# A change to a kernel

A Trainium2 kernel in Tile. Each change is traced through the code before it is run; then its result is given, and at the end why.

## The kernel

This version passes the check below.

~~~python
from contextlib import ExitStack
import concourse.bass as bass
import concourse.tile as tile
from concourse import mybir
from concourse.masks import make_identity
from concourse._compat import with_exitstack
F32 = mybir.dt.float32
I32 = mybir.dt.int32
AF = mybir.ActivationFunctionType
ALU = mybir.AluOpType
AX = mybir.AxisListType
PSUM = bass.MemoryType.PSUM
P = 128
S = 512
D = 256
H = 16
DH = 16
FF = 768
NT = S // P
NC = D // P
NF = FF // P
HALF = 32
NG = 4
WIN = P + 2 * HALF
W = NG + WIN
KC = W // 2
STARTS = [min(max(P * t - HALF, 0), S - WIN) for t in range(NT)]
SCALE = 0.25
DEQUANT = 1.0 / 127.0
EPS = 1e-5
MASKED = -1.0e30
C_PAR = 0
C_HEAD = C_PAR + 2
C_PERM = C_HEAD + 8
C_COS = C_PERM + P
C_SIN = C_COS + S
C_MASK = C_SIN + S
C_ALL = C_MASK + NT * W
G_MASK = 0
G_DIAG = G_MASK + NT * W
G_SEL = G_DIAG + D
G_ALL = G_SEL + NG
U = 64
NU = S // U
KP = HALF + S + HALF
SCORES = "scores"
SCORES_SLOT = 2.6
B_SLOTS = 89.0
A_WORK = 50.0
F_WORK = 31.0
SWAP = [i ^ 1 for i in range(32)]
@with_exitstack
def kernel_body(
    ctx: ExitStack,
    tc: tile.TileContext,
    x: bass.AP,
    wq: bass.AP,
    wk: bass.AP,
    wv: bass.AP,
    wo: bass.AP,
    bqk: bass.AP,
    bv: bass.AP,
    bo: bass.AP,
    wqkv: bass.AP,
    wout: bass.AP,
    bout: bass.AP,
    w_gate: bass.AP,
    w_up: bass.AP,
    w_down: bass.AP,
    c_all: bass.AP,
    c_glob: bass.AP,
    c_spread: bass.AP,
    out: bass.AP,
):
    nc = tc.nc
    B = x.shape[0]
    const = ctx.enter_context(tc.tile_pool(name="const", bufs=1))
    xpool = ctx.enter_context(tc.tile_pool(name="xpool", bufs=4))
    w1 = ctx.enter_context(tc.tile_pool(name="w1", bufs=1))
    w2 = ctx.enter_context(tc.tile_pool(name="w2", bufs=2))
    w3 = ctx.enter_context(tc.tile_pool(name="w3", bufs=3))
    ps_s = ctx.enter_context(tc.tile_pool(name="ps_s", bufs=1, space=PSUM))
    ps_y = ctx.enter_context(tc.tile_pool(name="ps_y", bufs=1, space=PSUM))
    ps_u = ctx.enter_context(tc.tile_pool(name="ps_u", bufs=3, space=PSUM))
    def load_x(b):
        t = xpool.tile([P, NT, D], F32, tag="x", name=f"x_{b}")
        nc.sync.dma_start(t, x[b].rearrange("(t p) d -> p t d", p=P))
        return t
    x_next = load_x(0)
    ident = const.tile([P, P], F32, tag="ident", name="ident")
    make_identity(nc, ident)
    masks = const.tile([P, C_PERM], F32, tag="masks", name="masks")
    nc.scalar.dma_start(masks, c_all[:, 0:C_PERM])
    perm = w1.tile([P, P], F32, tag="db", name="perm")
    nc.scalar.dma_start(perm, c_all[:, C_PERM : C_PERM + P])
    cos = const.tile([P, S], F32, tag="cos", name="cos")
    nc.scalar.dma_start(cos, c_all[:, C_COS : C_COS + S])
    sins = const.tile([P, S], F32, tag="sins", name="sins")
    nc.scalar.dma_start(sins, c_all[:, C_SIN : C_SIN + S])
    cglob = const.tile([H * NG, G_ALL - G_DIAG], F32, tag="cglob", name="cglob")
    nc.scalar.dma_start(cglob, c_glob[:, G_DIAG:G_ALL])
    par_mask = masks[:, C_PAR : C_PAR + 2]
    head_mask = masks[:, C_HEAD : C_HEAD + 8]
    g_diag = cglob[:, 0:D]
    g_sel = cglob[:, D : D + NG]
    def load_w(ap, name, n=NC):
        t = const.tile([P, n, ap.shape[1]], F32, tag=name, name=name)
        nc.sync.dma_start(t, ap.rearrange("(c p) e -> p c e", p=P))
        return t
    wq_sb = load_w(wq, "wq_sb")
    wk_sb = load_w(wk, "wk_sb")
    wv_sb = load_w(wv, "wv_sb")
    wo_sb = load_w(wo, "wo_sb")
    bqk_sb = const.tile([P, 2, NC], F32, tag="bqk_sb", name="bqk_sb")
    nc.scalar.dma_start(bqk_sb, bqk)
    bv_sb = const.tile([P, NC], F32, tag="bv_sb", name="bv_sb")
    nc.scalar.dma_start(bv_sb, bv.rearrange("(c p) -> p c", p=P))
    bias_sb = {}
    for name, ap in (("bo", bo), ("bout", bout)):
        t = const.tile([P, D], F32, tag=name, name=name)
        nc.scalar.dma_start(t, ap.partition_broadcast(P))
        bias_sb[name] = t
    sign = const.tile([P, 1], F32, tag="sign", name="sign")
    nc.vector.tensor_reduce(sign, perm, AX.X, ALU.add, negate=True)
    nc.vector.tensor_scalar(sins, sins, sign, None, ALU.mult)
    mask3 = const.tile([P, 3, P], F32, tag="mask3", name="mask3")
    nc.gpsimd.memset(mask3, 0.0)
    for i in range(2):
        rows = mask3[U * i : U * i + U]
        for low in (True, False):
            nc.gpsimd.affine_select(
                out=rows,
                in_=rows,
                pattern=[[0, 3], [1 if low else -1, P]],
                compare_op=ALU.is_ge,
                fill=MASKED,
                base=0 if low else 2 * HALF,
                channel_multiplier=-1 if low else 1,
            )
    nc.gpsimd.memset(mask3[0:U, 0, 0 : HALF + NG], MASKED)
    nc.gpsimd.memset(mask3[U:P, 2, P - HALF : P], MASKED)
    def dequant(ap, name, n, by):
        raw = w1.tile([P, n, ap.shape[1]], I32, tag="ht", name=f"raw_{name}")
        nc.sync.dma_start(raw, ap.rearrange("(c p) e -> p c e", p=P))
        t = const.tile([P, n, ap.shape[1]], F32, tag=name, name=name)
        nc.vector.tensor_scalar(t, raw, by, None, ALU.mult)
        return t
    wg_sb = dequant(w_gate, "wg_sb", NC, DEQUANT)
    wu_sb = dequant(w_up, "wu_sb", NC, DEQUANT)
    wd_sb = dequant(w_down, "wd_sb", NF, 0.5 * DEQUANT)
    wqkv_sb = load_w(wqkv, "wqkv_sb")
    wout_sb = load_w(wout, "wout_sb")
    neg_half = const.tile([P, NT], F32, tag="neg_half", name="neg_half")
    nc.gpsimd.memset(neg_half, -0.5)
    va = const.tile([P, NT, H // 2, 3, DH], F32, tag="va", name="va")
    vb = const.tile([P, NT, H // 2, 3, DH], F32, tag="vb", name="vb")
    vw = [const.tile([P, NT, H // 2, 3, DH], F32, tag=f"vw{i}", name=f"vw{i}") for i in range(2)]
    kp = const.tile([P, NC, KP], F32, tag="kp", name="kp")
    for t in (va, vb, *vw, kp):
        nc.gpsimd.memset(t, 0.0)
    ps = ps_u.tile([P, S], F32, tag="u", name="ps_bo")
    for kc in range(NC):
        nc.tensor.matmul(
            ps[:, :D],
            bv_sb[:, kc : kc + 1].to_broadcast([P, P]),
            wo_sb[:, kc, :],
            start=(kc == 0),
            stop=(kc == NC - 1),
        )
    nc.vector.tensor_tensor(bias_sb["bo"], bias_sb["bo"], ps[:, :D], ALU.add)
    def normalize(xt, tag):
        stats = w2.tile([P, NT, 6], F32, tag="stats", name=f"stats_{tag}")
        mv = w2.tile([P, NT, 2], F32, tag="mv", name=f"mv_{tag}")
        for t in range(NT):
            nc.vector.bn_stats(stats[:, t, :], xt[:, t, :])
            nc.vector.bn_aggr(mv[:, t, :], stats[:, t, :])
        rstd = w2.tile([P, NT], F32, tag="rstd", name=f"rstd_{tag}")
        nc.gpsimd.tensor_scalar(rstd, mv[:, :, 1], EPS, None, ALU.add)
        nc.gpsimd.tensor_tensor(rstd, rstd, neg_half, ALU.pow)
        xn = w1.tile([P, NT, D], F32, tag="xn", name=f"xn_{tag}")
        for t in range(NT):
            nc.vector.tensor_scalar(
                xn[:, t, :],
                xt[:, t, :],
                mv[:, t, 0:1],
                rstd[:, t : t + 1],
                ALU.subtract,
                ALU.mult,
            )
        return xn
    def turned(xn, tag):
        xnt = w2.tile([P, NC, S], F32, tag="xnt", name=f"xnt_{tag}")
        for c in range(NC):
            ps = ps_u.tile([P, S], F32, tag="u", name=f"lt_{tag}_{c}")
            for t in range(NT):
                nc.tensor.transpose(
                    ps[:, t * P : (t + 1) * P], xn[:, t, c * P : (c + 1) * P], ident
                )
            if c == 0:
                nc.vector.tensor_copy(xnt[:, c, :], ps)
            else:
                nc.scalar.copy(xnt[:, c, :], ps)
        return xnt
    def add_bias(xt, name):
        nc.gpsimd.tensor_tensor(
            xt, xt, bias_sb[name].unsqueeze(1).to_broadcast([P, NT, D]), ALU.add
        )
    def project_out(xt, t, y_of, w_sb, n, tag):
        po = ps_u.tile([P, S], F32, tag="u", name=f"po_{tag}_{t}")
        for c in range(n):
            nc.tensor.matmul(
                po[:, :D], y_of(c), w_sb[:, c, :], start=(c == 0), stop=(c == n - 1)
            )
        nc.vector.tensor_tensor(xt[:, t, :], xt[:, t, :], po[:, :D], ALU.add)
    def values(dst, xnt, w_sb, lo, tag):
        for t in range(NT):
            ps = ps_u.tile([P, S], F32, tag="u", name=f"psv_{tag}_{t}")
            for kc in range(NC):
                nc.tensor.matmul(
                    ps[:, :D],
                    xnt[:, kc, t * P : (t + 1) * P],
                    w_sb[:, kc, lo : lo + D],
                    start=(kc == 0),
                    stop=(kc == NC - 1),
                )
            src = ps[:, :D].rearrange("p (g two d) -> p g two d", two=2, d=DH)
            if t % 2:
                nc.vector.tensor_copy(dst[:, t, :, 0::2, :], src)
            else:
                nc.scalar.copy(dst[:, t, :, 0::2, :], src)
            yield 0.9
    def channels(xnt, w_sb, lo, tag):
        ps = ps_u.tile([P, S], F32, tag="u", name=f"psc_{tag}")
        for kc in range(NC):
            nc.tensor.matmul(
                ps, w_sb[:, kc, lo : lo + P], xnt[:, kc, :], start=(kc == 0), stop=(kc == NC - 1)
            )
        return ps
    def by_channel(rden, n, pool, tag, name):
        rdc = pool.tile([P, n, H, DH], F32, tag=tag, name=name)
        nc.gpsimd.tensor_copy(rdc, rden.unsqueeze(3).to_broadcast([P, n, H, DH]))
        return rdc.rearrange("p n h d -> p n (h d)")
    def split_heads(dst, src, oc):
        for par in range(2):
            nc.vector.tensor_scalar(
                dst[:, par, oc, :], src, par_mask[:, par : par + 1], None, ALU.mult
            )
    def window_attention(b, xt, xnt):
        add_bias(xt, "bo")
        q = [w3.tile([P, S], F32, tag="tmp", name=f"q_{b}_{oc}") for oc in range(NC)]
        qp = w1.tile([P, 2, NC, S], F32, tag="qa", name=f"qa_{b}")
        for oc in range(NC):
            ps = channels(xnt, wk_sb, oc * P, f"ka{b}_{oc}")
            nc.scalar.activation(
                kp[:, oc, HALF : HALF + S], ps, AF.Identity, bias=bqk_sb[:, 1, oc : oc + 1]
            )
            ps = channels(xnt, wq_sb, oc * P, f"qa{b}_{oc}")
            nc.scalar.activation(q[oc], ps, AF.Identity, bias=bqk_sb[:, 0, oc : oc + 1])
            split_heads(qp, q[oc], oc)
            yield 3.6
        yield from values(va, xnt, wv_sb, 0, f"a{b}")
        nc.sync.dma_start(vw[0][HALF:P], va[0 : P - HALF])
        nc.sync.dma_start(vw[0][0:HALF, 1:NT], va[P - HALF : P, 0 : NT - 1])
        nc.sync.dma_start(vw[1][0 : P - HALF], va[HALF:P])
        nc.sync.dma_start(vw[1][P - HALF : P, 0 : NT - 1], va[0:HALF, 1:NT])
        kg = w1.tile([P, NC, 8, NG], F32, tag="kg", name=f"kg_{b}")
        for oc in range(NC):
            nc.gpsimd.tensor_tensor(
                kg[:, oc],
                kp[:, oc, HALF : HALF + NG].unsqueeze(1).to_broadcast([P, 8, NG]),
                head_mask.unsqueeze(2).to_broadcast([P, 8, NG]),
                ALU.mult,
            )
        sgp = ps_u.tile([P, NT, H * NG], F32, tag="u", name=f"sgp_{b}")
        for t in range(NT):
            for oc in range(NC):
                nc.tensor.matmul(
                    sgp[:, t, oc * 32 : oc * 32 + 32],
                    q[oc][:, t * P : (t + 1) * P],
                    kg[:, oc],
                    start=True,
                    stop=True,
                )
        sg = w1.tile([P, NT, 4, NC, 2 * NG], F32, tag="sg", name=f"sg_{b}")
        for oc in range(NC):
            nc.vector.tensor_copy(
                sg[:, :, :, oc, :],
                sgp[:, :, oc * 32 : oc * 32 + 32].rearrange("p t (j m) -> p t j m", j=4),
            )
        xg = w1.tile([P, NC, H, NG], F32, tag="xg", name=f"xg_{b}")
        nc.gpsimd.tensor_copy(xg, xnt[:, :, 0:NG].unsqueeze(2).to_broadcast([P, NC, H, NG]))
        vg_ps = ps_u.tile([P, S], F32, tag="u", name=f"vgp_{b}")
        for kc in range(NC):
            nc.tensor.matmul(
                vg_ps[: H * NG, :D],
                xg[:, kc],
                wv_sb[:, kc, :],
                start=(kc == 0),
                stop=(kc == NC - 1),
            )
        vg = w1.tile([H * NG, D], F32, tag="vg", name=f"vg_{b}")
        nc.vector.tensor_tensor(vg, vg_ps[: H * NG, :D], g_diag, ALU.mult)
        glob = global_queries(b, q)
        next(glob)
        yield 3.0
        def scores(t):
            mask = mask3[:, 0 if t == 0 else 2 if t == NT - 1 else 1, :]
            sc = w2.tile([P, 4, NC, 2, P + NG], F32, tag="sc", name=f"sc_{b}_{t}")
            flat = sc.rearrange("p j c two w -> p (j c two) w")
            small = w2.tile([P, 2, H], F32, tag="small", name=f"sm_{b}_{t}")
            rden = w2.tile([P, 1, H], F32, tag="rden_a", name=f"rda_{b}_{t}")
            kept[t] = sc, rden
            nc.vector.tensor_copy(
                flat[:, :, P:], sg[:, t].rearrange("p j c (two n) -> p (j c two) n", two=2)
            )
            ps = ps_s.tile([P, 4, NC, 2, P], F32, tag="s", name=f"sa_{b}_{t}")
            for oc in range(NC):
                for par in range(2):
                    for half in range(2):
                        for j in range(4):
                            rows = slice(32 * j, 32 * j + 32)
                            u = 2 * t + half
                            nc.tensor.matmul(
                                ps[U * half : U * half + U, j, oc, par, :],
                                qp[rows, par, oc, u * U : (u + 1) * U],
                                kp[rows, oc, u * U : u * U + P],
                                start=True,
                                stop=True,
                            )
            nc.vector.tensor_tensor(
                flat[:, :, 0:P],
                ps.rearrange("p j c two w -> p (j c two) w"),
                mask.unsqueeze(1).to_broadcast([P, H, P]),
                ALU.add,
            )
            for hs in (slice(0, H // 2), slice(H // 2, H)):
                part = flat[:, hs, :]
                nc.vector.tensor_reduce(small[:, 0, hs], part, AX.X, ALU.max, negate=True)
                nc.gpsimd.tensor_tensor(
                    part,
                    part,
                    small[:, 0, hs].unsqueeze(2).to_broadcast([P, H // 2, P + NG]),
                    ALU.add,
                )
                nc.scalar.activation(part, part, AF.Exp, scale=SCALE)
                nc.vector.tensor_reduce(small[:, 1, hs], part, AX.X, ALU.add)
            nc.vector.reciprocal(
                rden[:, 0, :].rearrange("p (c j two) -> p j c two", c=NC, j=4),
                small[:, 1, :].rearrange("p (j c two) -> p j c two", c=NC, j=4),
            )
        def weighted(t, at_last=None):
            sc, rden = kept.pop(t)
            pg_ps = ps_u.tile([P, S], F32, tag="u", name=f"pgp_{b}_{t}")
            pq = w2.tile([P, H * NG], F32, tag="pq", name=f"pq_{b}_{t}")
            for oc in range(NC):
                nc.gpsimd.tensor_copy(
                    pq[:, oc * 32 : oc * 32 + 32].rearrange("p (j two n) -> p j two n", j=4, n=NG),
                    sc[:, :, oc, :, P:],
                )
            nc.tensor.transpose(pg_ps[: H * NG, :P], pq, ident)
            rdc = by_channel(rden, 1, w1, "rdc", f"rdca_{b}_{t}")
            for oc in range(NC):
                nc.tensor.transpose(
                    pg_ps[:, (1 + oc) * P : (2 + oc) * P],
                    rdc[:, 0, oc * P : (oc + 1) * P],
                    ident,
                )
            pg = w2.tile([P, 1 + NC, P], F32, tag="pg", name=f"pgs_{b}_{t}")
            nc.vector.tensor_copy(pg[: H * NG, 0, :], pg_ps[: H * NG, :P])
            nc.scalar.copy(pg[:, 1:, :], pg_ps[:, P : 3 * P])
            db = pg[:, 1:, :]
            parts = [(oc, par) for oc in range(NC) for par in range(2)]
            pts = []
            def turn(oc, par):
                ps = ps_u.tile([P, 4, P], F32, tag="u", name=f"tp_{b}_{t}_{oc}_{par}")
                for j in range(4):
                    nc.tensor.transpose(ps[:, j, :], sc[:, j, oc, par, 0:P], ident)
                pt = w3.tile([P, 4, P], F32, tag="pt", name=f"pt_{b}_{t}_{oc}_{par}")
                if par:
                    nc.vector.tensor_copy(pt, ps)
                else:
                    nc.scalar.copy(pt, ps)
                pts.append(pt)
            turn(*parts[0])
            yield 1.2
            y_ps = ps_u.tile([P, NC, P], F32, tag="u", name=f"ya_{b}_{t}")
            for n, (oc, par) in enumerate(parts):
                if n == 0:
                    for c in range(NC):
                        nc.tensor.matmul(
                            y_ps[:, c, :],
                            vg[:, c * P : (c + 1) * P],
                            pg[: H * NG, 0, :],
                            start=(c == 0),
                            stop=False,
                            skip_group_check=True,
                        )
                for half in range(2):
                    for j in range(4):
                        nc.tensor.matmul(
                            y_ps[32 * j : 32 * j + 32, oc, U * half : U * half + U],
                            vw[half][:, t, 4 * oc + j, par : par + 2, :],
                            pts[n][:, j, U * half : U * half + U],
                            start=False,
                            stop=True,
                            skip_group_check=True,
                        )
                if n + 1 < len(parts):
                    turn(*parts[n + 1])
                if n == 2 and at_last:
                    at_last()
                if n + 1 < len(parts):
                    yield 1.4
            yt = w2.tile([P, NC, P], F32, tag="yta", name=f"yt_{b}_{t}")
            nc.vector.tensor_tensor(yt, y_ps, db, ALU.mult)
            if t == 0:
                nc.scalar.copy(yt[:, :, 0:NG], kept["glob"])
            kept[t] = yt
        def finish(t):
            yt = kept.pop(t)
            project_out(xt, t, lambda c: yt[:, c, :], wo_sb, NC, f"a{b}")
            yield 0.9
        kept = {}
        yield SCORES
        scores(0)
        yield 0.0
        next(glob)
        yield 0.5
        next(glob)
        yield 2.0
        for t in range(NT):
            if t + 1 < NT:
                yield SCORES
                scores(t + 1)
                yield 0.0
            yield from weighted(t, (lambda: kept.update(glob=next(glob))) if t == 0 else None)
            yield 1.4
            if t:
                yield from finish(t - 1)
        yield from finish(NT - 1)
    def global_queries(b, q):
        R = H * NG
        qg = w1.tile([P, NC, 8, NG], F32, tag="qg", name=f"qg_{b}")
        ps = ps_u.tile([P, S], F32, tag="u", name=f"gq_{b}")
        for oc in range(NC):
            nc.gpsimd.tensor_tensor(
                qg[:, oc],
                q[oc][:, 0:NG].unsqueeze(1).to_broadcast([P, 8, NG]),
                head_mask.unsqueeze(2).to_broadcast([P, 8, NG]),
                ALU.mult,
            )
            nc.tensor.matmul(
                ps[32 * oc : 32 * oc + 32, :],
                qg[:, oc],
                kp[:, oc, HALF : HALF + S],
                start=True,
                stop=True,
            )
        gp = w3.tile([R, S], F32, tag="tmp", name=f"gp_{b}")
        small = w1.tile([R, 4], F32, tag="gsmall", name=f"gsm_{b}")
        nc.vector.tensor_reduce(small[:, 0:1], ps[:R, :], AX.X, ALU.max)
        nc.vector.tensor_scalar(small[:, 1:2], small[:, 0:1], -SCALE, None, ALU.mult)
        nc.scalar.activation(
            gp, ps[:R, :], AF.Exp, bias=small[:, 1:2], scale=SCALE, accum_out=small[:, 2:3]
        )
        nc.vector.reciprocal(small[:, 3:4], small[:, 2:3])
        yield
        tp = ps_u.tile([P, NT, R], F32, tag="u", name=f"tg_{b}")
        for c in range(NT):
            nc.tensor.transpose(tp[:, c, :], gp[:, c * P : (c + 1) * P], ident[:R, :R])
        pg = w1.tile([P, NT, R], F32, tag="pgq", name=f"pgq_{b}")
        nc.scalar.copy(pg, tp)
        yield
        og = ps_u.tile([P, S], F32, tag="u", name=f"og_{b}")
        for c in range(NT):
            nc.tensor.matmul(
                og[:R, :D],
                pg[:, c, :],
                va[:, c, :, 0::2, :],
                start=(c == 0),
                stop=(c == NT - 1),
            )
        om = w1.tile([R, D], F32, tag="om", name=f"om_{b}")
        nc.vector.scalar_tensor_tensor(
            om, og[:R, :D], small[:, 3:4], g_diag, ALU.mult, ALU.mult
        )
        yield
        yp = ps_u.tile([P, NC, NG], F32, tag="u", name=f"yg_{b}")
        for oc in range(NC):
            nc.tensor.matmul(
                yp[:, oc, :], om[:, oc * P : (oc + 1) * P], g_sel, start=True, stop=True
            )
        yg = w1.tile([P, NC, NG], F32, tag="yg", name=f"ygs_{b}")
        nc.vector.tensor_copy(yg, yp)
        yield yg
    def feed_forward(b, xt, xnt, tag, between=lambda f: None):
        ht = w1.tile([P, NF, S], F32, tag="ht", name=f"ht_{tag}{b}")
        for f in range(NF):
            gate = channels(xnt, wg_sb, f * P, f"g{tag}{b}_{f}")
            th = w3.tile([P, S], F32, tag="tmp", name=f"th_{tag}{b}_{f}")
            nc.scalar.activation(th, gate, AF.Tanh, scale=0.5)
            nc.vector.scalar_tensor_tensor(th, th, 1.0, gate, ALU.add, ALU.mult)
            yield 1.7
            up = channels(xnt, wu_sb, f * P, f"u{tag}{b}_{f}")
            nc.vector.tensor_tensor(ht[:, f, :], th, up, ALU.mult)
            between(f)
            yield 1.7
        for t in range(NT):
            project_out(
                xt, t, lambda c: ht[:, c, t * P : (t + 1) * P], wd_sb, NF, f"{tag}{b}"
            )
            yield 2.6
    def rotary_attention(b, xt, xnt):
        add_bias(xt, "bout")
        yield 2.0
        yield from values(vb, xnt, wqkv_sb, 2 * D, f"b{b}")
        def rotated(dst, src, t1):
            nc.vector.stream_shuffle(t1, src, SWAP)
            nc.gpsimd.tensor_tensor(dst, src, cos, ALU.mult)
            nc.vector.tensor_tensor(t1, t1, sins, ALU.mult)
            nc.vector.tensor_tensor(dst, dst, t1, ALU.add)
        qp = w1.tile([P, 2, NC, S], F32, tag="qb", name=f"qb_{b}")
        qr = w1.tile([P, 2, NC, S], F32, tag="qr", name=f"qr_{b}")
        kt = w1.tile([P, NC, S], F32, tag="kt", name=f"kt_{b}")
        kr = w1.tile([P, NC, S], F32, tag="kr", name=f"kr_{b}")
        for oc in range(NC):
            tmp = w2.tile([P, 4, S], F32, tag="ptb", name=f"tmpb_{b}_{oc}")
            qt, qrt = tmp[:, 0, :], tmp[:, 1, :]
            ps = channels(xnt, wqkv_sb, oc * P, f"qb{b}_{oc}")
            nc.scalar.copy(qt, ps)
            split_heads(qp, qt, oc)
            rotated(qrt, qt, tmp[:, 2, :])
            split_heads(qr, qrt, oc)
            yield 1.5
            ps = channels(xnt, wqkv_sb, D + oc * P, f"kb{b}_{oc}")
            nc.scalar.copy(kt[:, oc, :], ps)
            rotated(kr[:, oc, :], kt[:, oc, :], tmp[:, 3, :])
            yield 1.5
        den = w1.tile([P, NT, H], F32, tag="den", name=f"den_{b}")
        for oc in range(NC):
            for par in range(2):
                for t in range(NT):
                    ps = ps_s.tile([P, 4, S], F32, tag="s", name=f"dn_{b}_{oc}_{par}_{t}")
                    for j in range(4):
                        rows = slice(32 * j, 32 * j + 32)
                        nc.tensor.matmul(
                            ps[:, j, :],
                            qp[rows, par, oc, t * P : (t + 1) * P],
                            kt[rows, oc, :],
                            start=True,
                            stop=True,
                        )
                    for j in range(4):
                        h = 8 * oc + 2 * j + par
                        nc.scalar.activation(
                            ps[:, j, :],
                            ps[:, j, :],
                            AF.Exp,
                            scale=SCALE,
                            accum_out=den[:, t, h : h + 1],
                        )
                    yield 3.2
        rden = w1.tile([P, NT, H], F32, tag="rden", name=f"rden_{b}")
        nc.vector.reciprocal(rden, den)
        db = w1.tile([P, NC, S], F32, tag="db", name=f"db_{b}")
        rdc = by_channel(rden, NT, w2, "ptb", f"rdcb_{b}")
        def turn_den(oc):
            bp = ps_u.tile([P, S], F32, tag="u", name=f"dbp_{b}_{oc}")
            for t in range(NT):
                nc.tensor.transpose(
                    bp[:, t * P : (t + 1) * P], rdc[:, t, oc * P : (oc + 1) * P], ident
                )
            nc.scalar.copy(db[:, oc, :], bp)
        yt = db
        strips = [slice(32 * j, 32 * j + 32) for j in range(4)]
        y_of = {}
        def numerators(oc, segments):
            tag = f"{b}_{oc}_{segments[0][0]}_{segments[0][1]}"
            ps = ps_s.tile([P, 4, S], F32, tag="s", name=f"nm_{tag}")
            for c, par, at in segments:
                n = S - c * P
                for j, rows in enumerate(strips):
                    nc.tensor.matmul(
                        ps[:, j, at : at + n],
                        kr[rows, oc, c * P : (c + 1) * P],
                        qr[rows, par, oc, c * P :],
                        start=True,
                        stop=True,
                    )
            pt = w2.tile([P, 4, S], F32, tag="ptb", name=f"ptb_{tag}")
            nc.scalar.activation(pt, ps, AF.Exp, scale=SCALE)
            for _, _, at in segments:
                nc.gpsimd.affine_select(
                    out=pt[:, :, at : at + P],
                    in_=pt[:, :, at : at + P],
                    pattern=[[0, 4], [1, P]],
                    compare_op=ALU.is_ge,
                    fill=0.0,
                    base=0,
                    channel_multiplier=-1,
                )
            return pt
        def products(oc, segments, pt):
            if oc not in y_of:
                y_of[oc] = ps_y.tile([P, S], F32, tag="y", name=f"yb_{b}_{oc}"), set()
            y_ps, seen = y_of[oc]
            for c, par, at in segments:
                n = S - c * P
                seen.add((c, par))
                for j, rows in enumerate(strips):
                    nc.tensor.matmul(
                        y_ps[rows, c * P :],
                        vb[:, c, 4 * oc + j, par : par + 2, :],
                        pt[:, j, at : at + n],
                        start=len(seen) == 1,
                        stop=len(seen) == 2 * NT,
                    )
            if len(seen) == 2 * NT:
                nc.vector.tensor_tensor(yt[:, oc, :], y_ps, db[:, oc, :], ALU.mult)
        fits = [[(0, 0, 0)], [(0, 1, 0)]]
        fits += [[(1, par, 0), (3, par, S - P)] for par in range(2)]
        fits += [[(2, 0, 0), (2, 1, S // 2)]]
        groups = [(oc, segments) for oc in range(NC) for segments in fits]
        pts = []
        for i, g in enumerate(groups):
            if i == 1:
                turn_den(0)
                turn_den(1)
            pts.append(numerators(*g))
            if i:
                products(*groups[i - 1], pts[i - 1])
            yield 2.0
        products(*groups[-1], pts[-1])
        yield 1.5
        for t in range(NT):
            project_out(
                xt, t, lambda c: yt[:, c, t * P : (t + 1) * P], wout_sb, NC, f"b{b}"
            )
            yield 1.0
    def chain(*parts):
        for p in parts:
            yield from p
    def store(b):
        nc.sync.dma_start(out[b].rearrange("(t p) d -> p t d", p=P), xs[b])
        yield 0.0
    def alone(work):
        for _ in work:
            pass
    def side_by_side(lead, lead_len, *streams):
        total = lead_len + NT * SCORES_SLOT * (len(streams) > 1)
        streams = [[0.0, *s, None] for s in streams]
        at = 0.0
        while True:
            waiting = [s for s in streams if s[3] == SCORES and s[0] <= at / total]
            if waiting:
                s = waiting[0]
                s[3] = None
                next(s[1])
                at += SCORES_SLOT
            else:
                step = next(lead, None)
                if step is None:
                    break
                at += step
            for s in streams:
                while s[0] < at / total and s[3] != SCORES:
                    step = next(s[1], None)
                    if step is None:
                        s[0] = 9.0
                    elif step == SCORES:
                        s[3] = SCORES
                    else:
                        s[0] += step / s[2]
        for s in streams:
            alone(s[1])
    xs = {0: x_next, 1: load_x(1)}
    xn = {}
    xnt = {}
    def norm(stage, b):
        xn[stage] = normalize(xs[b], f"{stage}{b}")
    def turn(stage, b):
        xnt[stage] = turned(xn[stage], f"{stage}{b}")
    def local(b, wait=0.0, rest=0.0):
        yield wait
        norm("a", b)
        yield 4.0
        turn("a", b)
        yield from window_attention(b, xs[b], xnt["a"])
        norm("f", b)
        yield 4.0
        turn("f", b)
        yield rest
    def rotary(b):
        turn("b", b)
        yield from rotary_attention(b, xs[b], xnt["b"])
    def feeds(b):
        if b + 1 < B:
            yield from feed_forward(b + 1, xs[b + 1], xnt["f"], "f")
        if b:
            norm("h", b - 1)
            yield 3.0
            turn("h", b - 1)
            yield from feed_forward(b - 1, xs[b - 1], xnt["h"], "h")
            yield from store(b - 1)
    with tc.manual_schedule(engines={mybir.EngineType.PE}):
        alone(local(0))
        side_by_side(
            feed_forward(0, xs[0], xnt["f"], "f"), F_WORK, (local(1), A_WORK)
        )
        for b in range(B):
            norm("b", b)
            if b + 2 < B:
                xs[b + 2] = load_x(b + 2)
            streams = []
            if b + 2 < B:
                wait, rest = 0.14 * A_WORK, 0.04 * A_WORK
                streams.append((local(b + 2, wait, rest), A_WORK + wait + rest))
            streams.append((feeds(b), F_WORK * ((b + 1 < B) + (b > 0)) + 3.0 * (b > 0)))
            side_by_side(rotary(b), B_SLOTS, *streams)
        norm("h", B - 1)
        turn("h", B - 1)
        alone(chain(feed_forward(B - 1, xs[B - 1], xnt["h"], "h"), store(B - 1)))
def _constants():
    import numpy as np
    p = np.arange(P)
    c_all = np.zeros((P, C_ALL), np.float32)
    for par in range(2):
        c_all[:, C_PAR + par] = (p // DH) % 2 == par
    for h in range(P // DH):
        c_all[:, C_HEAD + h] = p // DH == h
    even = p[p % 2 == 0]
    c_all[even + 1, C_PERM + even] = -1.0
    c_all[even, C_PERM + even + 1] = 1.0
    i = ((p % DH) // 2).astype(np.float32)
    theta = np.power(np.float32(10000.0), np.float32(-2.0) * (i - np.float32(1.0)) / np.float32(DH))
    ang = np.arange(S, dtype=np.float32)[None, :] * theta.astype(np.float32)[:, None]
    c_all[:, C_COS : C_COS + S] = np.cos(ang)
    c_all[:, C_SIN : C_SIN + S] = np.sin(ang)
    c_glob = np.zeros((H * NG, G_ALL), np.float32)
    seen = 0
    for t in range(NT):
        key = STARTS[t] + np.arange(WIN)
        query = P * t + p
        window = np.abs(query[:, None] - key[None, :]) <= HALF
        first = np.broadcast_to(t > 0, (P, NG))
        ok = np.concatenate([first, window | (key < NG)[None, :]], axis=1)
        at = C_MASK + t * W
        c_all[:, at : at + W] = np.where(ok, 0.0, MASKED)
        new = np.concatenate([np.zeros(NG, bool), key >= seen])
        c_glob[:, G_MASK + t * W : G_MASK + (t + 1) * W] = np.where(new, 0.0, MASKED)
        seen = STARTS[t] + WIN
    r = np.arange(H * NG)
    c_glob[:, G_DIAG : G_DIAG + D] = (np.arange(D) // DH)[None, :] == (r // NG)[:, None]
    c_glob[:, G_SEL : G_SEL + NG] = np.arange(NG)[None, :] == (r % NG)[:, None]
    c_spread = (np.arange(D) // DH)[None, :] == np.arange(H)[:, None]
    return c_all, c_glob, c_spread.astype(np.float32)
def kernel(**inputs):
    import numpy as np
    import concourse.bacc as bacc
    from concourse.bass_utils import run_bass_kernel_spmd
    a = {k.removeprefix("L0_"): np.asarray(v) for k, v in inputs.items()}
    c_all, c_glob, c_spread = _constants()
    cols = lambda v: v.reshape(NC, P).T
    sent = {
        "x": a["attn_a_x"],
        "wq": a["attn_a_Wq"].T,
        "wk": a["attn_a_Wk"].T,
        "wv": a["attn_a_Wv"].T,
        "wo": a["attn_a_Wo"].T,
        "bqk": np.stack([cols(a["attn_a_bq"]), cols(a["attn_a_bk"])], axis=1),
        "bv": a["attn_a_bv"],
        "bo": a["attn_a_bo"],
        "wqkv": a["attn_b_Wqkv"],
        "wout": a["attn_b_Wout"],
        "bout": a["attn_b_bout"],
        "w_gate": a["ffn_w_gate"].T,
        "w_up": a["ffn_w_up"].T,
        "w_down": a["ffn_w_down"].T,
        "c_all": c_all,
        "c_glob": c_glob,
        "c_spread": c_spread,
    }
    nc = bacc.Bacc("TRN2", target_bir_lowering=False, num_devices=1)
    arrays, args = {}, []
    for name, v in sent.items():
        v = np.ascontiguousarray(v)
        arrays[f"in_{name}_dram"] = v
        args.append(
            nc.dram_tensor(
                f"in_{name}_dram", v.shape, mybir.dt.from_np(v.dtype), kind="ExternalInput"
            ).ap()
        )
    args.append(
        nc.dram_tensor("out_0_dram", sent["x"].shape, F32, kind="ExternalOutput").ap()
    )
    with tile.TileContext(nc) as tc:
        kernel_body(tc, *args)
    r = run_bass_kernel_spmd(nc, [arrays], core_ids=[0])
    return r.results[0]["out_0_dram"]
~~~

## The check

Each version is built for the chip and then run in the instruction-level simulator with its race detector on. The run must end, and the outputs must be finite and agree with the reference within bounds. A version can fail by a data race, a semaphore race, a deadlock, NaN or inf, wrong values, a read of memory that it has not written, or a refusal by the build. The simulator fills memory that was never written with NaN and refuses most reads of bytes that still belong to an earlier tile. Tile gives a tile its slot at its first write; tiles of one tag take their slots in the order in which the code first writes them, while other ready work may be reordered; a deadlock over slots is found when the kernel is built. The race detector takes semaphore waits and drains, with what follows from them, as order. Queue order serves between TensorE's matmuls and transposes, except in the row-tile case below; on another engine it does not order a compute instruction's write after an earlier compute instruction's read, whatever the distance. It also counts as data races, when nothing orders them, two engines on one PSUM bank and 32-partition quadrant, reads included; two matmuls from different row tiles of one tiling mode into one bank and quadrant; and two Pool instructions in which different Q7 cores both read or both write the same 16 partitions, the cores being counted from each operand's start partition. A wait on an engine's compute instruction covers its earlier compute instructions. Most reads of SBUF or PSUM bytes last written under another tensor's name are refused, padding included.

## Change 1, to the kernel above

~~~diff
--- before.py
+++ after.py
@@ -44,10 +44,10 @@
 NU = S // U
 KP = HALF + S + HALF
 SCORES = "scores"
-SCORES_SLOT = 2.6
-B_SLOTS = 89.0
-A_WORK = 50.0
-F_WORK = 31.0
+SCORES_SLOT = 2.8
+B_SLOTS = 94.0
+A_WORK = 48.0
+F_WORK = 32.4
 SWAP = [i ^ 1 for i in range(32)]
 @with_exitstack
 def kernel_body(
@@ -257,7 +257,7 @@
             ps = channels(xnt, wq_sb, oc * P, f"qa{b}_{oc}")
             nc.scalar.activation(q[oc], ps, AF.Identity, bias=bqk_sb[:, 0, oc : oc + 1])
             split_heads(qp, q[oc], oc)
-            yield 3.6
+            yield 3.5
         yield from values(va, xnt, wv_sb, 0, f"a{b}")
         nc.sync.dma_start(vw[0][HALF:P], va[0 : P - HALF])
         nc.sync.dma_start(vw[0][0:HALF, 1:NT], va[P - HALF : P, 0 : NT - 1])
@@ -302,7 +302,7 @@
         nc.vector.tensor_tensor(vg, vg_ps[: H * NG, :D], g_diag, ALU.mult)
         glob = global_queries(b, q)
         next(glob)
-        yield 3.0
+        yield 4.0
         def scores(t):
             mask = mask3[:, 0 if t == 0 else 2 if t == NT - 1 else 1, :]
             sc = w2.tile([P, 4, NC, 2, P + NG], F32, tag="sc", name=f"sc_{b}_{t}")
@@ -382,7 +382,7 @@
                     nc.scalar.copy(pt, ps)
                 pts.append(pt)
             turn(*parts[0])
-            yield 1.2
+            yield 0.9
             y_ps = ps_u.tile([P, NC, P], F32, tag="u", name=f"ya_{b}_{t}")
             for n, (oc, par) in enumerate(parts):
                 if n == 0:
@@ -410,7 +410,7 @@
                 if n == 2 and at_last:
                     at_last()
                 if n + 1 < len(parts):
-                    yield 1.4
+                    yield 1.6 if n == 0 else 1.3
             yt = w2.tile([P, NC, P], F32, tag="yta", name=f"yt_{b}_{t}")
             nc.vector.tensor_tensor(yt, y_ps, db, ALU.mult)
             if t == 0:
@@ -427,14 +427,14 @@
         next(glob)
         yield 0.5
         next(glob)
-        yield 2.0
+        yield 3.7
         for t in range(NT):
             if t + 1 < NT:
                 yield SCORES
                 scores(t + 1)
                 yield 0.0
             yield from weighted(t, (lambda: kept.update(glob=next(glob))) if t == 0 else None)
-            yield 1.4
+            yield 0.8
             if t:
                 yield from finish(t - 1)
         yield from finish(NT - 1)
@@ -500,11 +500,11 @@
             th = w3.tile([P, S], F32, tag="tmp", name=f"th_{tag}{b}_{f}")
             nc.scalar.activation(th, gate, AF.Tanh, scale=0.5)
             nc.vector.scalar_tensor_tensor(th, th, 1.0, gate, ALU.add, ALU.mult)
-            yield 1.7
+            yield 1.75
             up = channels(xnt, wu_sb, f * P, f"u{tag}{b}_{f}")
             nc.vector.tensor_tensor(ht[:, f, :], th, up, ALU.mult)
             between(f)
-            yield 1.7
+            yield 1.75
         for t in range(NT):
             project_out(
                 xt, t, lambda c: ht[:, c, t * P : (t + 1) * P], wd_sb, NF, f"{tag}{b}"
@@ -559,7 +559,7 @@
                             scale=SCALE,
                             accum_out=den[:, t, h : h + 1],
                         )
-                    yield 3.2
+                    yield 3.4
         rden = w1.tile([P, NT, H], F32, tag="rden", name=f"rden_{b}")
         nc.vector.reciprocal(rden, den)
         db = w1.tile([P, NC, S], F32, tag="db", name=f"db_{b}")
@@ -629,7 +629,7 @@
             pts.append(numerators(*g))
             if i:
                 products(*groups[i - 1], pts[i - 1])
-            yield 2.0
+            yield 2.2
         products(*groups[-1], pts[-1])
         yield 1.5
         for t in range(NT):
@@ -647,49 +647,56 @@
         for _ in work:
             pass
     def side_by_side(lead, lead_len, *streams):
+        work = sum(s[1] for s in streams)
+        streams = [[s[2], (s[3] - s[2]) / s[1], s[0], None] for s in streams]
         total = lead_len + NT * SCORES_SLOT * (len(streams) > 1)
-        streams = [[0.0, *s, None] for s in streams]
-        at = 0.0
+        per_slot = work / total
+        at, budget = 0.0, 0.0
         while True:
             waiting = [s for s in streams if s[3] == SCORES and s[0] <= at / total]
             if waiting:
-                s = waiting[0]
-                s[3] = None
-                next(s[1])
-                at += SCORES_SLOT
+                waiting[0][3] = None
+                next(waiting[0][2])
+                step = SCORES_SLOT
             else:
                 step = next(lead, None)
                 if step is None:
                     break
-                at += step
-            for s in streams:
-                while s[0] < at / total and s[3] != SCORES:
-                    step = next(s[1], None)
-                    if step is None:
-                        s[0] = 9.0
-                    elif step == SCORES:
-                        s[3] = SCORES
-                    else:
-                        s[0] += step / s[2]
+            at += step
+            budget += step * per_slot
+            while budget > 0.0:
+                able = [s for s in streams if s[3] is None and s[0] <= at / total + 0.1]
+                if not able:
+                    break
+                s = min(able, key=lambda s: s[0])
+                step = next(s[2], None)
+                if step is None:
+                    streams.remove(s)
+                elif step == SCORES:
+                    s[3] = SCORES
+                else:
+                    s[0] += step * s[1]
+                    budget -= step
         for s in streams:
-            alone(s[1])
+            alone(s[2])
     xs = {0: x_next, 1: load_x(1)}
     xn = {}
     xnt = {}
     def norm(stage, b):
-        xn[stage] = normalize(xs[b], f"{stage}{b}")
+        for waiting in list(xn):
+            turn(*waiting)
+        xn[stage, b] = normalize(xs[b], f"{stage}{b}")
     def turn(stage, b):
-        xnt[stage] = turned(xn[stage], f"{stage}{b}")
-    def local(b, wait=0.0, rest=0.0):
-        yield wait
+        if (stage, b) in xn:
+            xnt[stage] = turned(xn.pop((stage, b)), f"{stage}{b}")
+    def local(b):
         norm("a", b)
-        yield 4.0
+        yield 1.0
         turn("a", b)
         yield from window_attention(b, xs[b], xnt["a"])
         norm("f", b)
-        yield 4.0
+        yield 1.0
         turn("f", b)
-        yield rest
     def rotary(b):
         turn("b", b)
         yield from rotary_attention(b, xs[b], xnt["b"])
@@ -698,14 +705,14 @@
             yield from feed_forward(b + 1, xs[b + 1], xnt["f"], "f")
         if b:
             norm("h", b - 1)
-            yield 3.0
+            yield 1.0
             turn("h", b - 1)
             yield from feed_forward(b - 1, xs[b - 1], xnt["h"], "h")
             yield from store(b - 1)
     with tc.manual_schedule(engines={mybir.EngineType.PE}):
         alone(local(0))
         side_by_side(
-            feed_forward(0, xs[0], xnt["f"], "f"), F_WORK, (local(1), A_WORK)
+            feed_forward(0, xs[0], xnt["f"], "f"), F_WORK, (local(1), A_WORK, 0.0, 1.0)
         )
         for b in range(B):
             norm("b", b)
@@ -713,9 +720,8 @@
                 xs[b + 2] = load_x(b + 2)
             streams = []
             if b + 2 < B:
-                wait, rest = 0.14 * A_WORK, 0.04 * A_WORK
-                streams.append((local(b + 2, wait, rest), A_WORK + wait + rest))
-            streams.append((feeds(b), F_WORK * ((b + 1 < B) + (b > 0)) + 3.0 * (b > 0)))
+                streams.append((local(b + 2), A_WORK, 0.12, 0.95))
+            streams.append((feeds(b), F_WORK * ((b + 1 < B) + (b > 0)), 0.0, 1.0))
             side_by_side(rotary(b), B_SLOTS, *streams)
         norm("h", B - 1)
         turn("h", B - 1)
~~~

### Trace

1. The diff, in order.
 - Constants: `SCORES_SLOT` 2.8, `B_SLOTS` 94.0, `A_WORK` 48.0, `F_WORK` 32.4. They feed only `side_by_side`.
 - `window_attention`: yields 3.5, 4.0, 0.9, 1.6/1.3, 3.7 and 0.8. No operand changes.
 - `feed_forward`: both yields 1.75. `rotary_attention`: yields 3.4 and 2.2.
 - `side_by_side`: a work budget, a per-stream start and end, a look-ahead of 0.1, and the least-advanced stream goes first.
 - `norm`/`turn`: `xn` is keyed by (stage, b), and pending turns run before a new normalize. Tags `xn` (1 slot) and `xnt` (2 slots).
 - `local`: the leading `wait` yield is gone, the yield between norm and turn is 1.0, and `rest` is gone. `feeds`: 1.0.
 - Calls: local(1) with 0.0 to 1.0, local(b+2) with 0.12 to 0.95, feeds with 0.0 to 1.0.

2. New operands. None of the hunks adds an engine instruction, changes a shape or alters an access pattern. Instruction legality, SBUF space and PSUM space are therefore as before. What changes is code order. TensorE is under `tc.manual_schedule(engines={mybir.EngineType.PE})`, so its order is the order in which these generators emit.

3. Tag `xn`, one slot. Question: can a normalize be emitted before the transposes of the previous xn? `for waiting in list(xn): turn(*waiting)` emits those transposes first, and `turn` pops the key. A later explicit `turn` finds no key and does nothing. `list(xn)` yields tuples, so `turn(*waiting)` gets a stage and a b. The tag closes.

4. The dict `xnt`. `feeds` reads `xnt["f"]` on its first `next`, which is the first pick of a round since its position is 0.0. local's `turn("f", b)` comes much later in the round, so the object taken belongs to b+1. This closes too.

5. Tag `tmp`, three slots: `q[0]`, `q[1]`, `gp`, `th`. Each `th` is read by the `up` product before the next `th` of that stream, and only one feed runs at a time. With q0, q1 and one th live, `gp` comes fourth, but every read of the q tiles (split_heads, the sgp matmuls, qg) is emitted before gp's write. There is no cycle here.

6. Tag `xnt`, two slots (`w2`, bufs=2). At the start of round b, the live tiles are `xnt_f{b+1}`, read by all gate and up channels of the first `feed_forward` in `feeds(b)`, and `xnt_b{b}`, written by `turn("b", b)` and read by rotary's values and by the q0, k0, q1 and k1 channels. A third tile, `xnt_a{b+2}`, must wait until one of these has had its last read. Question: is `turn("a", b+2)` emitted before rotary's k1 channels?

7. Rotary's emission and `at`. First step: turn b, add_bias, yield 2.0 → 2.0. Values t=0..3 at 0.9 each → 2.9, 3.8, 4.7, 5.6. Then q0 → 7.1, k0 → 8.6, q1 → 10.1, k1 → 11.6. The last read of `xnt_b` is emitted only when `at` becomes 11.6.

8. Round b=0 with B at least 3. Two streams: local(2) with position 0.12 and slope 0.83/48 = 0.01729; feeds(0) with position 0.0 and slope 1/32.4 = 0.03086 (F_WORK once, as b=0). total = 94 + 4·2.8 = 105.2; work = 80.4; per_slot = 0.76426.
 - at 2.0: budget 1.529. Limit 0.019+0.1 = 0.119, so local at 0.12 is not able. feeds: gate0, position 0.054, budget -0.221.
 - at 2.9: budget 0.466. feeds: up0, position 0.108, budget -1.284.
 - at 3.8: -0.596, nothing.
 - at 4.7: 0.092. feeds at 0.108 is below 0.12: gate1, position 0.162, budget -1.658.
 - at 5.6: -0.970, nothing.
 - at 7.1 (q0 just emitted): 0.176. local at 0.12 is least, limit 0.1675: `norm("a", 2)`, yield 1.0, position 0.1373, budget -0.824.
 - at 8.6 (k0 just emitted): 0.323. local at 0.1373 is below feeds at 0.162 and under the limit: its next step runs.

9. That step emits `turn("a", 2)`, then enters `window_attention` and runs without a yield through `channels(xnt, wk_sb, ...)` and the q channels for oc=0, up to `yield 3.5`. So the TensorE order is: rotary k0, the transposes for xnt_a2, the ka matmuls reading xnt_a2, and only later rotary q1 and k1. Of feeds, only gate0, up0 and gate1 have been emitted; up1 and every gate and up channel after it still read `xnt_f1`.

10. Slots at that point: `xnt_f1` has reads still to come (up1 through up5), and `xnt_b0` has q1 and k1 still to come. Both slots are held. The first write of `xnt_a2` (`nc.vector.tensor_copy(xnt[:, c, :], ps)`) needs one of them released. Release needs a TensorE matmul emitted after the ka matmuls, and the ka matmuls need `xnt_a2` written. With PE order fixed, this is a cycle.

11. Could reordering on another engine break it? The blocked reader and the reads that must release the slot are both matmuls on the manually ordered engine, so other engines' freedom does not help. The old code had `yield wait` of 7 out of 59, about 0.119 of 99.4, which is past 11.6; norm and then turn came after k1. The removed yield carried that order, and 0.12 with a look-ahead of 0.1 does not replace it.

12. Later rounds, briefly. For b ≥ 1 with a local, feeds has 64.8 of work and per_slot is 1.072. local is reached when feeds passes 0.12, near at 7 to 8, and its turn falls around at 9 to 10, again about where k1 is still unissued. The first `side_by_side` holds only f0 and a1 before f1, which fits two slots.

13. Forecast. The batch count is read from `x.shape[0]` and not printed; the cycle needs B of at least 3, which the `local(b + 2)` pipeline and four x slots suggest. Given that, the xnt slot cycle is certain and is met at the build, before any race or value could show. Nothing else found outranks it.

Verdict before the run: it deadlocks (chance of passing: 5 in 100).

### Result

The version deadlocked.

~~~text
DeadlockException: Deadlock detected!
Tile x_4_4181 (needed by I-4182, InstDMACopy from kernel.py::87) is waiting for a slot of tag 'x' of pool 'xpool' (bufs=4); all of that tag's slots are held by x_0_79, x_1_163, x_2_1622, x_3_2839.
Tile xnt_a2_1714 (needed by I-1726, InstTensorCopy from kernel.py::202) is waiting for a slot of tag 'xnt' of pool 'w2' (bufs=2); all of that tag's slots are held by xnt_b0_1624, xnt_f1_1567.
If the tiles on a line above must be live at the same time, raise bufs= for their tag or give some of them another tag.
  line 802, in kernel: with tile.TileContext(nc) as tc:
~~~

## Trying a fix

Steps 8 to 10 found this fault: the waiting `xnt_a2_1714` and holders `xnt_b0_1624` and `xnt_f1_1567` are their three tiles in two slots. The start 0.12 ignores the 0.1 look-ahead. `turn("a", b + 2)` must follow the k1 channels; the waiting `x_4_4181` is likely only a consequence.

~~~diff
--- before.py
+++ after.py
@@ -721,5 +721,5 @@
             streams = []
             if b + 2 < B:
-                streams.append((local(b + 2), A_WORK, 0.12, 0.95))
+                streams.append((local(b + 2), A_WORK, 0.22, 0.95))
             streams.append((feeds(b), F_WORK * ((b + 1 < B) + (b > 0)), 0.0, 1.0))
             side_by_side(rotary(b), B_SLOTS, *streams)
~~~

After q1, `at` is 10.1 and the limit 0.196, so local stays shut in every round that has it; even the step after k1, at 11.6, gives only 0.210. Thus `xnt_b` has all its reads emitted before `xnt_a` is written. Later, `h` follows the last read of the old `f`, and `a` is finished before the new `f`. The narrower span 0.22 to 0.95 shifts the interleaving; a second cycle hidden behind this one is the remaining, small risk. Chance of passing: 88 in 100.

The patched version passed the check.

The pass confirms that a later start for `local(b + 2)` closes the slot cycle, and no second deadlock stood behind it; the patched version was not run on a chip. The patch cures the fault. It gives up an earlier start for local and narrows its span to 0.73. The order still rests on pacing numbers: a start test in `side_by_side` would be another place to mend.

## Why change 1 failed

A tile's first write needs a free slot, and on the manually ordered engine the last reads that free one have to be emitted before the work that depends on that write. This follows from the fixed TensorE order and the slot rule printed under the check. Before the change, the leading `yield wait` and an admission test without a look-ahead kept `turn("a", b + 2)` behind k1. With 0.22, local first runs at `at` 15.0.

On a chip. The build stops while the instructions are being ordered, so no program exists and nothing reaches a chip.

The trace in hindsight. The forecast was right and by the real cause. Steps 8 to 10 decided it: the recounted positions (0.054, 0.108, 0.162, 0.1373) and budgets hold.

Step 12 is false where it says "its turn falls around at 9 to 10, again about where k1 is still unissued". For round 1 of the failing version, with per_slot 1.072, `norm` comes at 8.6; `feeds` at 0.135 precedes local at 0.1373 at 10.1, so `turn` falls at 11.6, just after k1. By this count that round does not repeat the cycle (not run). The patched version opens local only after k1 in every round that has one.

The open doubt about B in step 13 is settled: `x_4` exists, so B is at least 5.

To carry over. When interleaved generators emit a manually ordered engine's work, recount after any pacing change whether that engine's work that depends on a tile's first write is emitted while every tile holding its tag's slots still has reads to come on that engine. A look-ahead added to the limit that a start position is tested against lets that start come earlier.
